# Waits between the chunks of indirect gathers and scatters on the GpSimd queue, in pass0, pass1 and scatter_pass

A Trainium2 kernel in raw Bass, reviewed for correctness before it was run.

## The reference

~~~python
import numpy as np
import jax
import jax.numpy as jnp
def _softmax(x, axis=-1):
    return jax.nn.softmax(x, axis=axis)
def _gelu(x):
    return jax.nn.gelu(x, approximate=True)
def _silu(x):
    return jax.nn.silu(x)
def _sigmoid(x):
    return jax.nn.sigmoid(x)
def _layernorm(x, axis=-1, eps=1e-05):
    m = jnp.mean(x, axis=axis, keepdims=True)
    v = jnp.var(x, axis=axis, keepdims=True)
    return (x - m) / jnp.sqrt(v + eps)
def _scatter_add(tgt, idx, src, axis=0):
    return tgt.at[idx].add(src)
def _segment_sum(src, seg, n):
    return jax.ops.segment_sum(src, seg, n)
kernel_name = 'mk_gnn_resnorm_d4_gnn_r8_0df0b2'
def setup_inputs(seed: int=0):
    np.random.seed(seed)
    _w = jnp.asarray
    def _rec_inputs():
        import jax
        import jax.numpy as jnp
        _gk = jax.random.key(seed)
        x = -0.0001006 + 1 * jax.random.normal(jax.random.fold_in(_gk, 1), (12500, 48), jnp.float32)
        src = jax.random.randint(jax.random.fold_in(_gk, 2), (400000,), 0, 12500, jnp.int32)
        dst = jax.random.randint(jax.random.fold_in(_gk, 3), (400000,), 0, 12500, jnp.int32)
        _o = jnp.argsort(dst, stable=True)
        src = src[_o]
        dst = dst[_o]
        edge_attr_32 = 0.000189758 + 1.00013 * jax.random.normal(jax.random.fold_in(_gk, 13), (400000, 32), jnp.float32)
        edge_attr_40 = jax.random.uniform(jax.random.fold_in(_gk, 14), (400000, 40), jnp.float32, 0.0, 1)
        edge_weight = jax.random.uniform(jax.random.fold_in(_gk, 16), (400000,), jnp.float32, 0.0, 6.99999)
        node_type_119 = jax.random.randint(jax.random.fold_in(_gk, 17), (12500,), 0, 119, jnp.int32)
        node_vec = jax.random.uniform(jax.random.fold_in(_gk, 18), (12500,), jnp.float32, 0.0, 1.49999)
        return (x, src, dst, edge_attr_32, edge_attr_40, edge_weight, node_type_119, node_vec)
    x, src, dst, edge_attr_32, edge_attr_40, edge_weight, node_type_119, node_vec = _rec_inputs()
    def _L0_gnn_setup():
        import jax, jax.numpy as jnp
        import numpy as np
        N_NODES = 12500
        key = jax.random.key(seed)
        k1, k2, k3, k4, k5, k6 = jax.random.split(key, 6)
        node_dim, edge_dim, hidden = (48, 32, 128)
        E = 200000
        x = jax.random.normal(k1, (N_NODES, node_dim), dtype=jnp.float32)
        edge_index = jax.random.randint(k2, (2, E), 0, N_NODES, dtype=jnp.int64)
        edge_attr = jax.random.normal(k3, (E, edge_dim), dtype=jnp.float32)
        in_dim = 2 * node_dim + edge_dim
        s1 = 1.0 / np.sqrt(in_dim)
        s2 = 1.0 / np.sqrt(hidden)
        W1 = jax.random.uniform(k4, (in_dim, hidden), minval=-s1, maxval=s1, dtype=jnp.float32)
        b1 = jax.random.uniform(k5, (hidden,), minval=-s1, maxval=s1, dtype=jnp.float32)
        W2 = jax.random.uniform(k6, (hidden, node_dim), minval=-s2, maxval=s2, dtype=jnp.float32)
        b2 = jnp.zeros((node_dim,), dtype=jnp.float32)
        return {'x': x, 'edge_index': edge_index, 'edge_attr': edge_attr, 'W1': W1, 'b1': b1, 'W2': W2, 'b2': b2}
    _L0_gnn_all = _L0_gnn_setup()
    _L0_gnn_in = {k: v for k, v in _L0_gnn_all.items() if k in ('W1', 'b1', 'W2', 'b2')}
    del _L0_gnn_all
    def _L1_gnn_setup():
        import jax, jax.numpy as jnp
        import numpy as np
        N_NODES = 6250
        N_EDGES = 200000
        D_IN = 48
        D_OUT = 48
        key = jax.random.key(seed)
        k1, k2, k3, k4 = jax.random.split(key, 4)
        features = jax.random.normal(k1, (N_NODES, D_IN), dtype=jnp.float32)
        src = jax.random.randint(k2, (N_EDGES,), 0, N_NODES, dtype=jnp.int64)
        dst = jax.random.randint(k3, (N_EDGES,), 0, N_NODES, dtype=jnp.int64)
        std = np.sqrt(2.0 / (D_IN + D_OUT))
        W = jax.random.normal(k4, (D_OUT, D_IN), dtype=jnp.float32) * std
        b = jnp.zeros((D_OUT,), dtype=jnp.float32)
        return {'features': features, 'src': src, 'dst': dst, 'W': W, 'b': b}
    _L1_gnn_all = _L1_gnn_setup()
    _L1_gnn_in = {k: v for k, v in _L1_gnn_all.items() if k in ('W', 'b')}
    del _L1_gnn_all
    def _L2_gnn_setup():
        import jax, jax.numpy as jnp
        import numpy as np
        N_NODES = 12500
        N_EDGES = 200000
        IN_F = 48
        OUT_F = 48
        key = jax.random.key(seed)
        k1, k2, k3, k4 = jax.random.split(key, 4)
        x = jax.random.normal(k1, (N_NODES, IN_F), dtype=jnp.float32)
        edge_index = jax.random.randint(k2, (2, N_EDGES), 0, N_NODES, dtype=jnp.int32)
        bound = 1.0 / np.sqrt(IN_F)
        W = jax.random.uniform(k3, (OUT_F, IN_F), minval=-bound, maxval=bound, dtype=jnp.float32)
        b = jax.random.uniform(k4, (OUT_F,), minval=-bound, maxval=bound, dtype=jnp.float32)
        return {'x': x, 'edge_index': edge_index, 'W': W, 'b': b}
    _L2_gnn_all = _L2_gnn_setup()
    _L2_gnn_in = {k: v for k, v in _L2_gnn_all.items() if k in ('W', 'b')}
    del _L2_gnn_all
    def _L3_gnn_setup():
        import jax, jax.numpy as jnp
        import numpy as np
        CUTOFF = 6.0
        LN_EPS = 1e-05
        key = jax.random.key(seed)
        ks = jax.random.split(key, 16)
        N, E, H, R, NEL, G = (6250, 100000, 48, 40, 119, 32)
        inp = {'h': jax.random.normal(ks[0], (N, H), jnp.float32), 'edge_index': jax.random.randint(ks[1], (2, E), 0, N, jnp.int64), 'edge_attr': jax.random.uniform(ks[2], (E, R), jnp.float32), 'distances': jax.random.uniform(ks[3], (E,), jnp.float32) * 7.0, 'atom_z': jax.random.randint(ks[4], (N,), 0, NEL, jnp.int64), 'node_mult': jax.random.uniform(ks[5], (N,), jnp.float32) + 0.5, 'batch': jnp.zeros((N,), jnp.int64), 'W1': jax.random.normal(ks[6], (H, R), jnp.float32) / np.sqrt(R), 'b1': jax.random.normal(ks[7], (H,), jnp.float32) * 0.01, 'W2': jax.random.normal(ks[8], (H, H), jnp.float32) / np.sqrt(H), 'b2': jax.random.normal(ks[9], (H,), jnp.float32) * 0.01, 'emb': jax.random.normal(ks[10], (NEL, G), jnp.float32) * 0.01, 'adaptW': jax.random.normal(ks[11], (G, G), jnp.float32) * 0.01, 'gamma': jnp.ones((H,), jnp.float32), 'beta': jnp.zeros((H,), jnp.float32)}
        return inp
    _L3_gnn_all = _L3_gnn_setup()
    _L3_gnn_in = {k: v for k, v in _L3_gnn_all.items() if k in ('W1', 'b1', 'W2', 'b2', 'emb', 'adaptW', 'gamma', 'beta')}
    del _L3_gnn_all
    return {'x': x, 'src': src, 'dst': dst, 'edge_attr_32': edge_attr_32, 'edge_attr_40': edge_attr_40, 'edge_weight': edge_weight, 'node_type_119': node_type_119, 'node_vec': node_vec, 'L0_gnn_W1': _L0_gnn_in['W1'], 'L0_gnn_b1': _L0_gnn_in['b1'], 'L0_gnn_W2': _L0_gnn_in['W2'], 'L0_gnn_b2': _L0_gnn_in['b2'], 'L1_gnn_W': _L1_gnn_in['W'], 'L1_gnn_b': _L1_gnn_in['b'], 'L2_gnn_W': _L2_gnn_in['W'], 'L2_gnn_b': _L2_gnn_in['b'], 'L3_gnn_W1': _L3_gnn_in['W1'], 'L3_gnn_b1': _L3_gnn_in['b1'], 'L3_gnn_W2': _L3_gnn_in['W2'], 'L3_gnn_b2': _L3_gnn_in['b2'], 'L3_gnn_emb': _L3_gnn_in['emb'], 'L3_gnn_adaptW': _L3_gnn_in['adaptW'], 'L3_gnn_gamma': _L3_gnn_in['gamma'], 'L3_gnn_beta': _L3_gnn_in['beta']}
def reference(x, src, dst, edge_attr_32, edge_attr_40, edge_weight, node_type_119, node_vec, L0_gnn_W1, L0_gnn_b1, L0_gnn_W2, L0_gnn_b2, L1_gnn_W, L1_gnn_b, L2_gnn_W, L2_gnn_b, L3_gnn_W1, L3_gnn_b1, L3_gnn_W2, L3_gnn_b2, L3_gnn_emb, L3_gnn_adaptW, L3_gnn_gamma, L3_gnn_beta):
    import jax
    import jax.numpy as jnp
    def _L0_gnn_ref(x, edge_index, edge_attr, W1, b1, W2, b2):
        import jax, jax.numpy as jnp
        import numpy as np
        N_NODES = 12500
        src, dst = (edge_index[0], edge_index[1])
        x_i = x[dst]
        x_j = x[src]
        tmp = jnp.concatenate([x_i, x_j, edge_attr], axis=1)
        h = jax.nn.relu(tmp @ W1 + b1)
        msg = h @ W2 + b2
        out = jax.ops.segment_sum(msg, dst, num_segments=N_NODES)
        return out
    def _L1_gnn_ref(features, src, dst, W, b):
        import jax, jax.numpy as jnp
        import numpy as np
        N_NODES = 6250
        N_EDGES = 200000
        D_IN = 48
        D_OUT = 48
        n = features.shape[0]
        ones = jnp.ones(src.shape[0], dtype=features.dtype)
        out_deg = jax.ops.segment_sum(ones, src, num_segments=n)
        in_deg = jax.ops.segment_sum(ones, dst, num_segments=n)
        ci = jax.lax.rsqrt(jnp.maximum(out_deg, 1.0))
        cj = jax.lax.rsqrt(jnp.maximum(in_deg, 1.0))
        msg = features[src] * ci[src][:, None]
        agg = jax.ops.segment_sum(msg, dst, num_segments=n) * cj[:, None]
        h = jnp.where(in_deg[:, None] > 0, agg, features)
        out = jax.nn.relu(h @ W.T + b)
        return out
    def _L2_gnn_ref(x, edge_index, W, b):
        import jax, jax.numpy as jnp
        import numpy as np
        N_NODES = 12500
        N_EDGES = 200000
        IN_F = 48
        OUT_F = 48
        row, col = (edge_index[0], edge_index[1])
        n = x.shape[0]
        deg = jnp.bincount(row, length=n).astype(x.dtype)
        deg_inv_sqrt = jnp.where(deg > 0, jax.lax.rsqrt(jnp.where(deg > 0, deg, 1.0)), 0.0)
        norm = deg_inv_sqrt[row] * deg_inv_sqrt[col]
        msg = norm[:, None] * x[col]
        agg = jax.ops.segment_sum(msg, row, num_segments=n)
        out = agg @ W.T + b
        return jax.nn.relu(out)
    def _L3_gnn_ref(h, edge_index, edge_attr, distances, atom_z, node_mult, batch, W1, b1, W2, b2, emb, adaptW, gamma, beta):
        import jax, jax.numpy as jnp
        import numpy as np
        CUTOFF = 6.0
        LN_EPS = 1e-05
        src, dst = (edge_index[0], edge_index[1])
        N = h.shape[0]
        gate = jax.nn.silu(edge_attr @ W1.T + b1) @ W2.T + b2
        ei = emb[atom_z[src]]
        ej = emb[atom_z[dst]]
        adapt_logit = jnp.sum(ei * (ej @ adaptW.T), axis=-1, keepdims=True)
        gate = gate + adapt_logit
        cw = jnp.where(distances < CUTOFF, 0.5 * (jnp.cos(jnp.pi * distances / CUTOFF) + 1.0), 0.0)
        mj = node_mult[dst]
        msg = gate * h[dst] * (cw * mj)[:, None]
        agg = jax.ops.segment_sum(msg, src, num_segments=N)
        tot = jax.ops.segment_sum(mj, src, num_segments=N)
        agg = agg / jnp.clip(tot, 1e-08, None)[:, None]
        x = h + agg
        mu = jnp.mean(x, axis=-1, keepdims=True)
        var = jnp.mean(jnp.square(x - mu), axis=-1, keepdims=True)
        return (x - mu) / jnp.sqrt(var + LN_EPS) * gamma + beta
    edge_index = jnp.stack([src, dst])
    batch0 = jnp.zeros((12500,), jnp.int32)
    x = _layernorm(x + _L0_gnn_ref(x, edge_index, edge_attr_32, L0_gnn_W1, L0_gnn_b1, L0_gnn_W2, L0_gnn_b2), axis=-1)
    x = _layernorm(x + _L1_gnn_ref(x, src, dst, L1_gnn_W, L1_gnn_b), axis=-1)
    x = _layernorm(x + _L2_gnn_ref(x, edge_index, L2_gnn_W, L2_gnn_b), axis=-1)
    x = _layernorm(x + _L3_gnn_ref(x, edge_index, edge_attr_40, edge_weight, node_type_119, node_vec, batch0, L3_gnn_W1, L3_gnn_b1, L3_gnn_W2, L3_gnn_b2, L3_gnn_emb, L3_gnn_adaptW, L3_gnn_gamma, L3_gnn_beta), axis=-1)
    return x
_drawn_inputs = setup_inputs
def setup_inputs(seed=0):
    import zlib
    import numpy as np
    out = dict(_drawn_inputs(seed))
    spreads = {'L0_gnn_b2': (0.0, 0.1),
     'L1_gnn_b': (0.0, 0.1),
     'L3_gnn_gamma': (1.0, 0.2),
     'L3_gnn_beta': (0.0, 0.1)}
    factors = {'edge_attr_40': 5.424,
     'edge_weight': 4.697,
     'node_vec': 7.341,
     'L3_gnn_b1': 64.0,
     'L3_gnn_b2': 64.0,
     'L3_gnn_emb': 64.0,
     'L3_gnn_adaptW': 64.0}
    for name, (base, spread) in spreads.items():
        noise = np.random.default_rng([zlib.crc32(name.encode()), seed]).standard_normal(out[name].shape)
        drawn = base * np.exp(spread * noise) if base else spread * noise
        out[name] = jnp.asarray(drawn.astype(out[name].dtype))
    for name, factor in factors.items():
        out[name] = (out[name] * factor).astype(out[name].dtype)
    return out
~~~

## The kernel before

This version passed the check below.

Parts that the change does not touch are left out, as marked.

~~~python
import concourse.bass as bass
from concourse import mybir
from concourse.alu_op_type import AluOpType as ALU
from contextlib import ExitStack
import math
F32, BF16, F16, I32, I16 = mybir.dt.float32, mybir.dt.bfloat16, mybir.dt.float16, mybir.dt.int32, mybir.dt.int16
ACT = mybir.ActivationFunctionType
AX = mybir.AxisListType.X
ds = bass.ds
P = 128
CT = 5
NCH = 5
GT = CT * NCH
WN = 32
SPLIT = 3
WK = SPLIT * WN
WD = 6
SC = 3
ST = SC * CT
DT = GT - ST
GE = GT * P
CE = CT * P
F = 48
H0 = 128
EA, EB = 32, 40
NTYPE, G = 119, 32
BW = H0 + G
YW = F + G
F2 = 2 * F
LOW = 4096.0
BUILT = 5
MW = F + 1
CUTOFF = 6.0
LN_EPS = 1e-5
BANK = 512
AHEAD = 3
ROUND_BIT = 512
GROUPS = (40, 28, 20, 15, 12, 10)
PARTS = len(GROUPS)
OW = MW + 1
RB = (10, 10, 10, 10)
LINE = 16
RT = sum(RB)
RUN = 10
# ... lines 45 to 80 left out
def gnn(nc, a, out):
    pl = Plan(*a["size"])
    N, E, NT, NG, NB, NP = pl.N, pl.E, pl.NT, pl.NG, pl.NB, pl.NP
    def dram(name, shape, dt=F32):
        return nc.dram_tensor(name, shape, dt, kind="Internal").ap()
# ... lines 86 to 103 left out
    with ctx:
        def sb(name, shape, dt=F32):
            return ctx.enter_context(nc.sbuf_tensor(name, shape, dt))
# ... lines 107 to 124 left out
        ps = ctx.enter_context(nc.psum_tensor("ps", [P, 8 * BANK], F32))
        with nc.sbuf_tensor("degrow", [1, NP], F32) as degrow:
# ... lines 127 to 131 left out
        with ExitStack() as dense:
            def tile(name, shape, dt):
                return dense.enter_context(nc.sbuf_tensor(name, shape, dt))
# ... lines 135 to 145 left out
class Stage:
# ... lines 147 to 155 left out
    def sb(self, name, shape, dt=F32):
        return self.ctx.enter_context(self.nc.sbuf_tensor(f"{self.name}_{name}", shape, dt))
    def sem(self, name):
        self.sems.append(self.nc.alloc_semaphore(f"{self.name}_{name}"))
# ... lines 160 to 162 left out
def prologue(nc, pl, a, d, r, ps):
    NT, NG, E, NB = pl.NT, pl.NG, pl.E, pl.NB
    M = NCH + 1
    CB, NC = pl.CB, pl.NC
    CN = CB * P
    KX = 65
    HALVES = [(0, (CB + 1) // 2), ((CB + 1) // 2, CB)]
# ... lines 170 to 379 left out
def pass0(nc, pl, a, d, r, ps):
    NG, NB, NT = pl.NG, pl.NB, pl.NT
# ... lines 382 to 386 left out
    KW = WN + EA
    SET = NCH * H0
    with Stage(nc, "l0") as s:
# ... lines 390 to 402 left out
        dcolf = s.sb("dcolf", [P, GT])
        slo = s.sb("slo", [P, GT], I32)
        shi = s.sb("shi", [P, GT], I32)
        slof = s.sb("slof", [P, GT], BF16)
        shif = s.sb("shif", [P, GT], BF16)
        hlo = s.sb("hlo", [P, NCH, CT, P], BF16)
        hhi = s.sb("hhi", [P, NCH, CT, NB], BF16)
        w_in, win_in, deg_out = s.sem("w_in"), s.sem("win_in"), s.sem("deg_out")
        sd_in = [s.sem(f"sd_in{c}") for c in range(NCH)]
        eat_in = s.sem("eat_in")
        dstb_in = s.sem("dstb_in")
        gat = [s.sem(f"gat{c}") for c in range(NCH)]
        est = [s.sem(f"est{c}") for c in range(NCH)]
        wz = s.sem("wz")
        count_ready = s.sem("count_ready")
        oht_ready = s.sem("oht_ready")
        pre_ready = s.sem("pre_ready")
        pre_added = s.sem("pre_added")
        hid_ready = s.sem("hid_ready")
        hid_free = s.sem("hid_free")
        ohe_ready = s.sem("ohe_ready")
        acc_ready = s.sem("acc_ready")
        acc_added = s.sem("acc_added")
        hs_ready = s.sem("hs_ready")
        hs_sum = s.sem("hs_sum")
        hist_free, hist_copied, hist_out, self_hist = (s.sem(k) for k in ("hist_free", "hist_copied", "hist_out", "self_hist"))
        sd_used = s.sem("sd_used")
        win_used = s.sem("win_used")
        self_nid, self_rel, self_sd = (s.sem(k) for k in ("self_nid", "self_rel", "self_sd"))
        block = s.block()
        @block.sync
        def _(sp):
            with sp.Fori(0, NG) as g:
                starts, rounds, before, _last = load_group(sp, "sp", pl, r, g)
                sp.wait_ge(sd_used, g + 1)
                sp.nop(nofuse=True)
                sp.dma_start(dstb[:, ds((g % 2) * GE, GE)], d["ids16"][0:1, ds(g * GE, GE)].to_broadcast([WN, GE])).then_inc(dstb_in, 16)
                for c in range(NCH):
                    t0 = g * GT + c * CT
                    sp.wait_ge(hid_ready, g * NCH + c + 1)
                    sp.nop(nofuse=True)
                    sp.dma_start(sd[:, chunk_cols(c), :], a["sd"][:, ds(t0, CT), :]).then_inc(sd_in[c], 16)
                sp.wait_ge(dstb_in, (g + 1) * 16)
                sp.wait_ge(wz, 1)
                sp.nop(nofuse=True)
                with sp.Fori(0, rounds) as k:
                    w = before + k
                    sp.wait_ge(win_used, w + 1)
                    sp.nop(nofuse=True)
                    for c in range(NCH):
                        sp.dma_start(rhs[0:WN, ds(rhs_set(w, k) * SET + c * H0, H0)],
                                     d["atab"][ds(window_at(nc, pl, starts[c], k), WN), :]).then_inc(win_in, 16)
                    sp.wait_ge(win_in, (w + 1) * 16 * NCH)
                    sp.nop(nofuse=True)
            sp.wait_ge(sd_used, NG + 1)
            sp.dma_start(dstb[:, (NG % 2) * GE:(NG % 2 + 1) * GE], d["ids16"][0:1, (NG - 1) * GE:NG * GE].to_broadcast([WN, GE])).then_inc(dstb_in, 16)
            sp.wait_ge(dstb_in, (NG + 1) * 16)
            with sp.Fori(NG - 1, NG) as g:
                _starts, _rounds, _before, last = load_group(sp, "sp", pl, r, g)
                sp.wait_ge(acc_added, last * (2 * NCH) + (2 * NCH + 1))
                sp.nop(nofuse=True)
            sp.dma_start(d["degs"].rearrange("(o b) p -> o (b p)", o=1), degrow[:, :]).then_inc(deg_out, 16)
            sp.wait_ge(deg_out, 16)
        @block.gpsimd
        def _(pool):
            with pool.Fori(0, NG) as g:
                for c in range(NCH):
                    pool.wait_ge(sd_in[c], (g + 1) * 16)
                    pool.wait_ge(hid_ready, g * NCH + c + 1)
                    pool.wait_ge(est[c], (g + 1) * 16)
                    pool.nop(nofuse=True)
                    if c:
                        pool.wait_ge(gat[c - 1], (g + 1) * 16 * CT)
                        pool.nop(nofuse=True)
                    for t in range(c * CT, (c + 1) * CT):
                        pool.indirect_dma_start(rows[:, t, :], None, d["btab"], bass.IndirectOffsetOnAxis(
                            ap=sd[:, t, 0:1], axis=0)).then_inc(gat[c], 16)
        @block.vector
        def _(dve):
            v = nc.vector
            v.memset(rhs[:, :], 0.0)
            v.memset(ones[:, :], 1.0).then_inc(wz, 1)
            v.tensor_copy(count_row, r["iota_row"][:, :]).then_inc(count_ready, 1)
            dve.wait_ge(count_ready, 1)
            dve.sem_inc(pre_added, 2)
            dve.sem_inc(acc_added, 1)
            dve.sem_inc(self_rel, 1)
            v.memset(hsrc, 0.0).then_inc(hist_free, 1)
            dve.sem_inc(hist_out, 16)
            dve.sem_inc(sd_used, 1)
            dve.sem_inc(ohe_ready, 1)
            def one_hot(g, c):
                v.tensor_tensor(lhs[0:WN, chunk_edges(c)], bc(nid[:, c:c + 1], [WN, CE]), dstb[:, ds((g % 2) * GE + c * CE, CE)], ALU.is_equal).then_inc(oht_ready, 1)
            def first_nodes(g):
                base = r["basef"][0:WN, ds(g, 1), :]
                v.tensor_scalar(nid[:, :], base.rearrange("p o c -> p (o c)"), r["iota_p"][0:WN, :], None, ALU.add).then_inc(self_nid, 1)
            first_nodes(0)
            dve.wait_ge(self_nid, 1)
            dve.wait_ge(dstb_in, 16)
            for c in range(AHEAD):
                one_hot(0, c)
            for part in range(PARTS):
              with dve.Fori(pl.begin[part], pl.begin[part] + GROUPS[part]) as g:
                starts, rounds, before, last = load_group(dve, "dve", pl, r, g)
                base = r["basef"][:, ds(g, 1), :]
                for c in range(NCH):
                    dve.wait_ge(sd_in[c], (g + 1) * 16)
                v.tensor_copy(dcolf[:, :], sd[:, :, 1]).then_inc(self_sd, 1)
                v.tensor_scalar(slo[:, :], sd[:, :, 0], 127, None, ALU.bitwise_and).then_inc(self_sd, 1)
                v.tensor_scalar(shi[:, :], sd[:, :, 0], 7, None, ALU.arith_shift_right).then_inc(self_sd, 1)
                dve.wait_ge(self_sd, g * 5 + 3)
                dve.sem_inc(sd_used, 1)
                dve.wait_ge(self_rel, before + g + 1)
                v.tensor_tensor(drel[:, :].rearrange("p (c t) -> p c t", t=CT), dcolf[:, :].rearrange("p (c t) -> p c t", t=CT),
                                bc(base.rearrange("p o c -> p c o"), [P, NCH, CT]), ALU.subtract).then_inc(self_rel, 1)
                v.tensor_copy(slof[:, :], slo[:, :]).then_inc(self_sd, 1)
                v.tensor_copy(shif[:, :], shi[:, :]).then_inc(self_sd, 1)
                def source_digits(c):
                    v.tensor_tensor(hlo[:, c, :, :], bc(count_row[:, None, :], [P, CT, P]),
                                    bc(slof[:, chunk_cols(c)].rearrange("p (t o) -> p t o", o=1), [P, CT, P]), ALU.is_equal)
                    v.tensor_tensor(hhi[:, c, :, :], bc(count_row[:, None, 0:NB], [P, CT, NB]),
                                    bc(shif[:, chunk_cols(c)].rearrange("p (t o) -> p t o", o=1), [P, CT, NB]), ALU.is_equal).then_inc(hs_ready, 1)
                def by_edge(steps, i):
                    dve.wait_ge(self_rel, steps)
                    dve.wait_ge(ohe_ready, i * 2 + 1)
                    v.tensor_tensor(ohe[:, :, :], bc(count_row[:, None, 0:WN], [P, GT, WN]),
                                    bc(drel[:, :].rearrange("p (t o) -> p t o", o=1), [P, GT, WN]), ALU.is_equal).then_inc(ohe_ready, 1)
                    dve.wait_ge(ohe_ready, i * 2 + 2)
                    v.tensor_copy(oheb[:, :, :, :].rearrange("p c t n -> p (c t) n"), ohe[:, :, :]).then_inc(ohe_ready, 1)
                with dve.Fori(0, rounds) as k:
                    w = before + k
                    n = w * NCH
                    made = n + g * AHEAD
                    dve.wait_ge(self_nid, w + g + 1)
                    for c in range(NCH):
                        if c + AHEAD < NCH:
                            one_hot(g, c + AHEAD)
                        dve.wait_ge(gat[c], (g + 1) * 16 * CT)
                        dve.wait_ge(pre_ready, n + c + 6)
                        v.tensor_tensor(rows[:, chunk_cols(c), 0:H0], rows[:, chunk_cols(c), 0:H0],
                                        pre[c % 2].rearrange("p (t h) -> p t h", h=H0), ALU.add).then_inc(pre_added, 1)
                        if c == NCH // 2:
                            by_edge(before + g + 2, w + before)
                    dve.wait_ge(oht_ready, made + NCH)
                    v.tensor_scalar(nid[:, :], nid[:, :], float(WN), None, ALU.add).then_inc(self_nid, 1)
# ... lines 548 to 656 left out
def epilogue0(nc, pl, a, d, r, ps):
    NB = pl.NB
# ... lines 659 to 834 left out
def pass1(nc, pl, a, d, r, ps):
    NG, NB, TT, HB = pl.NG, pl.NB, pl.TT, pl.HB
    MOST = max(pl.steps)
    ADDS = SC + DT
# ... lines 839 to 846 left out
    PB = BANK // NB
    totals = [ps[:, (4 + q // PB) * BANK + q % PB * NB:(4 + q // PB) * BANK + (q % PB + 1) * NB] for q in range(PARTS)]
    acc = r["acc"]
    LB = 4
    batches = [(b, min(LB, NB - b)) for b in range(0, NB, LB)]
    with Stage(nc, "l1") as s:
# ... lines 853 to 881 left out
        first_tile = s.sb("first_tile", [P, PARTS, NB])
        last_tile = s.sb("last_tile", [P, PARTS, NB])
        hist = s.sb("hist", [P, PARTS, CT * NB])
        begun = s.sb("begun", [MOST, PARTS, NB])
        block_no = s.sb("block_no", [MOST, PARTS, RT])
        blk = s.sb("blk", [MOST, PARTS, RT], I32)
        zero = s.sb("zero", [P, pl.ZT * OW])
        lone = s.sb("lone", [P, 2, LB, F])
        has_none = s.sb("has_none", [P, NB])
        tiles = s.sb("tiles", [P, PARTS, NB], I32)
        none_set, lone_made, lone_turned, lone_set = (s.sem(k) for k in ("none_set", "lone_made", "lone_turned", "lone_set"))
        hist_in, ids_in, ids_used = s.sem("hist_in"), s.sem("ids_in"), s.sem("ids_used")
        sd_in, group_done = s.sem("sd_in"), s.sem("group_done")
        gat = [s.sem(f"gat{c}") for c in range(SC)]
        zs, z_out = s.sem("zs"), s.sem("z_out")
        row_free, ohe_ready, acc_ready, acc_added = (s.sem(k) for k in ("row_free", "ohe_ready", "acc_ready", "acc_added"))
        ones_set, totals_ready, first_set, count_set = (s.sem(k) for k in ("ones_set", "totals_ready", "first_set", "count_set"))
        hot_ready, cum_ready, cum_read, rank_done = (s.sem(k) for k in ("hot_ready", "cum_ready", "cum_read", "rank_done"))
        okey_ready, built, taken, packed_ready = (s.sem(k) for k in ("okey_ready", "built", "taken", "packed_ready"))
        blk_ready, blk_out = s.sem("blk_ready"), s.sem("blk_out")
        self_id, self_key, self_shift, self_rank, self_prep, self_blk = (s.sem(k) for k in (
            "self_id", "self_key", "self_shift", "self_rank", "self_prep", "self_blk"))
        block = s.block()
        @block.sync
        def _(sp):
            with sp.Fori(0, NG) as g:
                sp.wait_ge(ids_used, g + 1)
                sp.nop(nofuse=True)
                sp.dma_start(ids[:, ds(g % 2, 1), :, :].rearrange("p o t k -> p (o t) k"), a["sd"][:, ds(g * GT, GT), :]).then_inc(ids_in, 16)
                sp.wait_ge(ids_in, (g + 1) * 16)
                sp.nop(nofuse=True)
                sp.wait_ge(group_done, g + 1)
                sp.nop(nofuse=True)
                sp.dma_start(sd[:, ds(g % 2, 1), :, :].rearrange("p o t k -> p (o t) k"), a["sd"][:, ds(g * GT, ST), :]).then_inc(sd_in, 16)
                sp.wait_ge(sd_in, (g + 1) * 16)
                sp.nop(nofuse=True)
            sp.wait_ge(blk_ready, RT + 1)
            for q, (step0, steps) in enumerate(zip(pl.step0, pl.steps)):
                sp.dma_start(d["blocks"][step0:step0 + steps, :], blk[0:steps, q, :]).then_inc(blk_out, 16)
            sp.wait_ge(blk_out, PARTS * 16)
        @block.scalar
        def _(act):
            order = d["order"].rearrange("(p t) f -> p (t f)", t=TT)
            KZ = pl.ZT * OW
            act.dma_start(hist[:, :, :], d["hist"]).then_inc(hist_in, 16)
            act.sem_inc(taken, 2)
            act.wait_ge(zs, 1)
            for q, (b, k) in enumerate(batches):
                act.wait_ge(lone_turned, q + 1)
                nc.scalar.activation(acc[0:F, b * P:(b + k) * P], turned[q % 2][:, 0:k * P], ACT.Copy).then_inc(lone_set, 1)
            with act.Fori(0, NG) as g:
                bodies, before, _last = load_bodies(act, "act", pl, r, g)
                act.dma_start(order[:, ds(g * KZ, KZ)], zero[:, :]).then_inc(z_out, 16)
                with act.Fori(0, bodies) as k:
                    w = before + k
                    for t in range(DT):
                        act.wait_ge(built, w * DT + t + 1 + BUILT)
                        if t == 0:
                            act.wait_ge(packed_ready, w + 1)
                        nc.scalar.activation(adj[:, :, t * WD:(t + 1) * WD].rearrange("p (h n) d -> p h n d", n=HB),
                                             pair[t % 2].rearrange("p h (n d) -> p h n d", d=WD), ACT.Copy).then_inc(taken, 1)
            act.wait_ge(z_out, NG * 16)
        @block.gpsimd
        def _(pool):
            def gather(g, slot, behind):
                pool.wait_ge(sd_in, (g + 1) * 16)
                pool.nop(nofuse=True)
                for c in range(SC):
                    if behind:
                        pool.wait_ge(gat[c], g * (16 * CT))
                        pool.nop(nofuse=True)
                    if c:
                        pool.wait_ge(gat[c - 1], (g + 1) * 16 * CT)
                        pool.nop(nofuse=True)
                    for t in range(c * CT, (c + 1) * CT):
                        pool.indirect_dma_start(rows[:, slot, t, :], None, d["y1"], bass.IndirectOffsetOnAxis(
                            ap=sd[:, slot, t, 0:1], axis=0)).then_inc(gat[c], 16)
            assert NG % 2 == 1
            with pool.Fori(0, 1) as g:
                gather(g, 0, False)
            with pool.Fori(0, NG // 2) as h:
                gather(2 * h + 1, 1, True)
                gather(2 * h + 2, 0, True)
        @block.vector
        def _(dve):
            v = nc.vector
            dve.sem_inc(ids_used, 2)
            dve.sem_inc(cum_read, 1)
            dve.sem_inc(self_shift, 1)
            v.memset(ones[:, :], 1.0).then_inc(ones_set, 1)
            v.memset(zero[:, :], 0.0).then_inc(zs, 1)
            v.tensor_scalar(has_none[:, :], r["indeg"][:, :], 0.0, None, ALU.is_le).then_inc(none_set, 1)
            v.tensor_scalar(earlier[:, :], r["iota_row"][:, :], r["iota_p"][:, :], None, ALU.is_gt)
            v.tensor_scalar(notearlier[:, :], r["iota_row"][:, :], r["iota_p"][:, :], None, ALU.is_le).then_inc(ones_set, 1)
            v.tensor_copy(count_row, r["iota_row"][:, :]).then_inc(count_set, 1)
            prep = links(dve, self_prep)
            v.memset(hacc, 0.0)
            v.memset(packed, 0.0)
            v.memset(r["uidx"][:, :], 0)
            prep(v.memset(blk[:, :, :], 0))
            prep(v.tensor_scalar(tile_p[:, :], r["iota_p"][:, :], float(RT), None, ALU.mult))
            prep(v.tensor_scalar(tile_no[:, :], r["iota_row"][:, 0:RT], tile_p[:, :], None, ALU.add))
            prep(v.tensor_scalar(base4[:, :, :], r["basef"][:, 0:NG, 0:SC], 4.0, None, ALU.mult))
            prep(v.tensor_scalar(r["dbase"][:, :, :], r["dbase"][:, :, :], 16.0, None, ALU.mult))
            for k in range(0, NB * WD, P):
                wide = min(P, NB * WD - k)
                prep(v.tensor_scalar(iota_key[:, k:k + wide], r["iota_row"][:, 0:wide], float(k + 1), None, ALU.add))
            done = 5 + -(-NB * WD // P)
            dve.wait_ge(totals_ready, 1)
            for q in range(PARTS):
                v.tensor_scalar(tiles[:, q, :], totals[q], float(P - 1), None, ALU.add).then_inc(self_prep, 1)
            dve.wait_ge(self_prep, done + PARTS)
            v.tensor_scalar(tiles[:, :, :], tiles[:, :, :], P.bit_length() - 1, None, ALU.arith_shift_right).then_inc(self_prep, 1)
            dve.wait_ge(self_prep, done + PARTS + 1)
            tilesf = prod[:, 0:2, :, :].rearrange("p c t b -> p (c t) b")[:, 0:PARTS, :]
            v.tensor_copy(tilesf, tiles[:, :, :]).then_inc(self_prep, 1)
            dve.wait_ge(self_prep, done + PARTS + 2)
            for q in range(PARTS):
                v.tensor_tensor_scan(last_tile[:, q, :], ones[:, 0:NB], tilesf[:, q, :], 0.0, ALU.mult, ALU.add).then_inc(self_prep, 1)
            dve.wait_ge(self_prep, done + 2 * PARTS + 2)
            v.tensor_tensor(first_tile[:, :, :], last_tile[:, :, :], tilesf, ALU.subtract).then_inc(self_prep, 1)
            dve.wait_ge(self_prep, done + 2 * PARTS + 3)
            for q in range(PARTS):
                v.tensor_scalar(last_tile[0:1, q, :], first_tile[0:1, q, :], float(P), float(pl.step0[q] * RT * P), ALU.mult, ALU.add).then_inc(first_set, 1)
            dve.wait_ge(count_set, 1)
            dve.sem_inc(acc_added, 1)
            dve.wait_ge(none_set, 1)
            for q, (b, k) in enumerate(batches):
                if q >= 2:
                    dve.wait_ge(lone_turned, q - 1)
                v.tensor_tensor(lone[:, q % 2, 0:k, :], r["x"][:, b:b + k, :], per_block(has_none[:, b:b + k], k), ALU.mult).then_inc(lone_made, 1)
            starts = [dve.alloc_register(f"dense{t}") for t in range(DT)]
            places = [dve.alloc_register(f"place_d{t}") for t in range(DT)]
            spots = [dve.alloc_register(f"place_s{c}") for c in range(SC)]
            step, left, over = (dve.alloc_register(f"window_{k}") for k in ("step", "left", "over"))
            for reg in places + spots:
                dve.reg_mov(reg, 0)
            def add_sums(w):
                dve.wait_ge(acc_ready, w + 1)
                at = [dve.snap(reg, min_val=0, max_val=pl.NP - WN) for reg in spots] + [dve.snap(reg, min_val=0, max_val=pl.ND * WD - WD) for reg in places]
                for i in range(ADDS):
                    dve.wait_ge(acc_added, w * ADDS + i + 1)
                    cols = acc[0:F, ds(at[i], WN)] if i < SC else acc[0:F2, ds(at[i], WD)]
                    more = hacc[:, i, :] if i < SC else packed[:, (i - SC) * WD:(i - SC + 1) * WD]
                    v.tensor_tensor(cols, cols, more, ALU.add).then_inc(acc_added, 1)
# ... lines 1027 to 1130 left out
        def _(pe):
# ... lines 1132 to 1154 left out
            def group(g, slot):
                bodies, before, _last = load_bodies(pe, "pe", pl, r, g)
                with pe.Fori(0, bodies) as k:
# ... lines 1158 to 1199 left out
                    for c in range(SC):
                        pe.wait_ge(gat[c], (g + 1) * 16 * CT)
                        for j in range(CT):
                            done = t_.matmul(hacc[:, c, :], rows[:, slot, c * CT + j, :], ohe[:, c * CT + j, :],
# ... lines 1204 to 1224 left out
def epilogue1(nc, pl, a, d, r, ps):
    NB = pl.NB
# ... lines 1227 to 1385 left out
def scatter_pass(nc, pl, a, d, r, ps, layer):
    NG, NB, NT, TT = pl.NG, pl.NB, pl.NT, pl.TT
    READ0 = GROUPS[0]
    gated = layer == 3
    EV = (CT + 1) // 2
    HE = EV * P
    pairs, singles, job0 = (GATES3 if gated else GATES2)
    JOBS = pairs + singles
    assert JOBS < READ0 and 2 * GATES2[0] + GATES2[1] == GATES3[2] and job0 + 2 * pairs + singles == (NG if gated else GATES3[2])
    EDGE = 32 if gated else 16
# ... lines 1396 to 1403 left out
    LW = MW if gated else YW
    SET = NCH * LW
# ... lines 1406 to 1409 left out
    WIDE = NB * MW
    agg = r["agg"]
    order = d["order"].rearrange("(p t) f -> p t f", t=TT)
    LAST = len(RB) - 1
    with Stage(nc, f"l{layer}") as s:
# ... lines 1415 to 1427 left out
        edge_in = s.sem("edge_in")
        sc = [s.sem(f"sc{c}") for c in range(NCH)]
        win_in = s.sem("win_in")
        win_used = s.sem("win_used")
# ... lines 1432 to 1474 left out
        def _(sp):
# ... lines 1476 to 1479 left out
                sp.dma_start(blk[:, ds(n % 2, 1), :, 0:RB[0]].rearrange("o q b k -> o (q b) k"), d["blocks"][ds(n, 1), :].rearrange("o (b k) -> o b k", k=RB[0])).then_inc(blk_in, 16)
                for b in range(len(RB)):
                    sp.wait_ge(red_ready, n * len(RB) + b + 1)
                    sp.nop(nofuse=True)
                    sp.dma_start(ordb[b][:, :, :], order[:, ds(n * RT + first[b], RB[b]), :]).then_inc(ord_in[b], 16)
            def load_edges(g):
                starts, rounds, before, _last = load_group(sp, "sp", pl, r, g)
                sp.wait_ge(group_done, g + 1)
                sp.nop(nofuse=True)
                sp.dma_start(dstb[:, ds((g % 2) * GE, GE)], d["ids16"][0:1, ds(g * GE, GE)].to_broadcast([WK, GE])).then_inc(ids_in, 16)
                with sp.Fori(0, rounds) as k:
                    w = before + k
                    sp.wait_ge(win_used, w + 1)
                    sp.nop(nofuse=True)
                    for c in range(NCH):
                        sp.dma_start(win[:, ds((w % 2) * SET + c * LW, LW)], table[ds(window_at(nc, pl, starts[c], k), WN), :, :].rearrange("n q f -> q n f")).then_inc(win_in, 16)
                    sp.wait_ge(win_in, (w + 1) * 16 * NCH)
                    sp.nop(nofuse=True)
                if gated:
                    sp.dma_start(dist[:, ds(g % 2, 1), :].rearrange("p o t -> p (o t)"), a["dist"][:, ds(g * GT, GT)]).then_inc(edge_in, 16)
                    sp.dma_start(gin[:, ds(g % 2, 1), :, :].rearrange("p o t f -> p (o t f)"), d["gates"][:, ds(g * GT, GT), :].rearrange("p t f -> p (t f)")).then_inc(edge_in, 16)
                else:
                    sp.dma_start(esr[:, ds(g % 2, 1), :, :].rearrange("p o t f -> p (o t f)"), d["esrc"][:, ds(g * GT, GT), :].rearrange("p t f -> p (t f)")).then_inc(edge_in, 16)
                sp.wait_ge(ids_in, (g + 1) * 16)
                sp.nop(nofuse=True)
                sp.wait_ge(edge_in, (g + 1) * EDGE)
                sp.nop(nofuse=True)
            def load_features(g, many):
                for j in range(many):
                    for c in range(NCH):
                        sp.wait_ge(z_ready, item0(g, many) + (j * NCH + c + 1 if many == 2 else NCH + c + 1))
                        sp.nop(nofuse=True)
                        sp.dma_start(eat[:, j, c, :], a["ea40P"][:, ds(job(g, many, j) * (NCH * HE) + c * HE, HE)]).then_inc(ea_in[j][c], 16)
            for begin, end, many in spans:
                with sp.Fori(begin, end) as g:
                    load_edges(g)
                    load_features(g, many)
            with sp.Fori(JOBS, READ0) as g:
                load_edges(g)
            for h in range(2):
                sp.wait_ge(made_out[h], stores(h) * 16 + 16)
            for part in range(1, PARTS):
                begin = pl.begin[part]
                with sp.Fori(begin, begin + 1) as g:
                    load_edges(g)
                    for c in range(NCH):
                        sp.wait_ge(sc[c], begin * CT * 16)
                    load_order(g - READ0)
                with sp.Fori(begin + 1, begin + GROUPS[part]) as g:
                    load_edges(g)
                    load_order(g - READ0)
            for c in range(NCH):
                sp.wait_ge(sc[c], NG * CT * 16)
            with sp.Fori(NG - READ0, pl.NS) as n:
                load_order(n)
        @block.gpsimd
        def _(pool):
            pool.memset(w1[:, :], 0.0)
            pool.memset(w2[:, :], 0.0)
            if gated:
                pool.memset(six[:, :], CUTOFF)
                pool.memset(half[:, :], 0.5)
                pool.memset(minus_half_pi[:, :], -math.pi / 2)
            pool.memset(sil[:, :, :], 1.0).then_inc(weights_set, 1)
            pool.wait_ge(zeros_set, 1)
            with pool.Fori(0, NG) as g:
                for c in range(NCH):
                    pool.wait_ge(u_ready, g * NCH + c + 1)
                    if gated:
                        pool.wait_ge(look_taken, g * NCH + c + 1)
                    pool.nop(nofuse=True)
                    if c:
                        pool.wait_ge(sc[c - 1], (g + 1) * 16 * CT)
                        pool.nop(nofuse=True)
                    for t in range(c * CT, (c + 1) * CT):
                        pool.indirect_dma_start(d["order"], bass.IndirectOffsetOnAxis(ap=uring[:, t:t + 1], axis=0),
                                                msg[:, t, :], None).then_inc(sc[c], 16)
            for c in range(NCH):
                pool.wait_ge(sc[c], NG * CT * 16)
        @block.vector
        def _(dve):
            v = nc.vector
            dve.sem_inc(group_done, 2)
            dve.sem_inc(self_nid, 1)
            dve.sem_inc(agg_added, RT + 2)
            dve.sem_inc(blk_in, 16)
            v.memset(zero[:, :], 0.0)
            if gated:
                v.memset(gate[:, :, :], 1.0)
            else:
                dve.sem_inc(logit_made, 1)
                v.memset(msg[:, :, :], 0.0)
            v.tensor_copy(count_row, r["iota_row"][:, :]).then_inc(count_set, 1)
            for q in range(SPLIT):
                v.tensor_scalar(in_win[q * WN:(q + 1) * WN, :], r["iota_p"][q * WN:(q + 1) * WN, :], float(-q * WN), None, ALU.add)
            for c in range(NCH):
                link = v.memset(look[c], 0.0)
            link.then_inc(count_set, 1)
            dve.wait_ge(count_set, 2)
            dve.sem_inc(zeros_set, 1)
            def block_digits(n, b):
                lo = ordb[b][:, :, MW:OW]
                dve.wait_ge(ord_in[b], (n + 1) * 16)
                v.tensor_tensor(ohs[b][:, :, :], bc(count_row[:, None, :], [P, RB[b], P]), bc(lo, [P, RB[b], P]), ALU.is_equal).then_inc(ohs_ready, 1)
            def block_sums(n, b):
                if b == 0:
                    dve.wait_ge(blk_in, (n + 2) * 16)
                    dve.wait_ge(agg_zero, 4)
                places = load_places(dve, "place", pl, r, blk, n, first[b], RB[b])
                dve.wait_ge(red_ready, n * len(RB) + b + 1 + len(RB))
                for k in range(RB[b]):
                    nth = first[b] + k
                    dve.wait_ge(agg_added, n * RT + nth + (RT + 1 if nth else RT + 2))
                    cols = agg[:, ds(places[k] + (nth % 2) * WIDE, MW)]
                    v.tensor_tensor(cols, cols, red[b % 2][:, k * MW:(k + 1) * MW], ALU.add).then_inc(agg_added, 1)
            def group(g, reading, late, head):
                n = g - READ0
                _starts, rounds, before, last = load_group(dve, "dve", pl, r, g)
                dve.wait_ge(self_nid, before + g + 1)
                v.tensor_scalar(nid[:, :], r["basef"][0:WK, ds(g, 1), :].rearrange("p o c -> p (o c)"), in_win[:, :], None, ALU.add).then_inc(self_nid, 1)
                if gated:
                    mine = ds(g * GT, GT)
                    dve.wait_ge(cut_made, g + 1)
                    slot = ds(g % 2, 1)
                    v.scalar_tensor_tensor(cwg[:, :], under[:, slot, :].rearrange("p o t -> p (o t)"), 0.0,
                                           cut[:, slot, :].rearrange("p o t -> p (o t)"), ALU.is_gt, ALU.mult).then_inc(self_coef, 1)
                    dve.wait_ge(self_coef, g + 1)
                    v.tensor_tensor(cwa[:, :], cwg[:, :], r["adapt"][:, mine], ALU.mult).then_inc(coef_ready, 1)
                with dve.Fori(0, rounds) as k:
                    w = before + k
                    m = w * NCH
                    dve.wait_ge(self_nid, w + g + 2)
                    dve.wait_ge(ids_in, (g + 1) * 16)
                    for c in range(NCH):
                        dve.wait_ge(look_ready, m + c + 1)
                        v.tensor_tensor(oht[:, chunk_edges(c)], bc(nid[:, c:c + 1], [WK, CE]), dstb[:, ds((g % 2) * GE + c * CE, CE)], ALU.is_equal).then_inc(oht_ready, 1)
                    dve.wait_ge(oht_ready, m + NCH)
                    v.tensor_scalar(nid[:, :], nid[:, :], float(WN), None, ALU.add).then_inc(self_nid, 1)
                if gated and not reading:
                    dve.wait_ge(edge_in, (g + 1) * EDGE)
                    dve.wait_ge(coef_ready, g + 1)
                    v.tensor_tensor(gate[:, :, 0:F], gin[:, ds(g % 2, 1), :, :].rearrange("p o t f -> p (o t) f"),
                                    bc(cwg[:, :].rearrange("p (t o) -> p t o", o=1), [P, GT, F]), ALU.mult).then_inc(self_gate, 1)
                    dve.wait_ge(self_gate, g + 1)
                    v.tensor_tensor(gate[:, :, 0:F], gate[:, :, 0:F], bc(cwa[:, :].rearrange("p (t o) -> p t o", o=1), [P, GT, F]), ALU.add).then_inc(gate_ready, NCH)
# ... lines 1625 to 1739 left out
        def _(act):
# ... lines 1741 to 1784 left out
            def group(g, head, reading, end, many):
# ... lines 1786 to 1791 left out
                def begin(c):
                    if not head:
                        act.wait_ge(sc[c], g * (CT * 16))
                    cols = ds(g * GT + c * CT, CT)
                    if not gated:
# ... lines 1797 to 1831 left out
def epilogue2(nc, pl, a, d, r, ps):
    NB = pl.NB
# ... lines 1834 to 1983 left out
def epilogue3(nc, pl, a, d, r, ps, out):
    NB, N = pl.NB, pl.N
# ... lines 1986 to 2145 left out
def kernel(**inputs):
# ... lines 2147 to 2169 left out
    a = {k: nc.dram_tensor(f"in_{k}", v.shape, mybir.dt.from_np(v.dtype), kind="ExternalInput").ap()
         for k, v in arrays.items()}
    a["size"] = (n, e)
    out = nc.dram_tensor("out_0", (n, F), F32, kind="ExternalOutput").ap()
# ... lines 2174 to 2177 left out
~~~

## The change

In three passes the GpSimd queue issues indirect DMAs in chunks of CT = 5, and it holds each chunk back until the previous one is far enough along. The new threshold lets a chunk start when four of the previous chunk's five transfers are counted, instead of all five. Descriptor generation for the next chunk then overlaps the tail of the last transfer. Consumers keep their own waits on the full count of each chunk.

~~~diff
--- before.py
+++ after.py
@@ -471,9 +471,9 @@
                     pool.wait_ge(hid_ready, g * NCH + c + 1)
                     pool.wait_ge(est[c], (g + 1) * 16)
                     pool.nop(nofuse=True)
                     if c:
-                        pool.wait_ge(gat[c - 1], (g + 1) * 16 * CT)
+                        pool.wait_ge(gat[c - 1], g * (16 * CT) + 16 * (CT - 1))
                         pool.nop(nofuse=True)
                     for t in range(c * CT, (c + 1) * CT):
                         pool.indirect_dma_start(rows[:, t, :], None, d["btab"], bass.IndirectOffsetOnAxis(
                             ap=sd[:, t, 0:1], axis=0)).then_inc(gat[c], 16)
@@ -950,9 +950,9 @@
                     if behind:
                         pool.wait_ge(gat[c], g * (16 * CT))
                         pool.nop(nofuse=True)
                     if c:
-                        pool.wait_ge(gat[c - 1], (g + 1) * 16 * CT)
+                        pool.wait_ge(gat[c - 1], g * (16 * CT) + 16 * (CT - 1))
                         pool.nop(nofuse=True)
                     for t in range(c * CT, (c + 1) * CT):
                         pool.indirect_dma_start(rows[:, slot, t, :], None, d["y1"], bass.IndirectOffsetOnAxis(
                             ap=sd[:, slot, t, 0:1], axis=0)).then_inc(gat[c], 16)
@@ -1548,9 +1548,9 @@
                     if gated:
                         pool.wait_ge(look_taken, g * NCH + c + 1)
                     pool.nop(nofuse=True)
                     if c:
-                        pool.wait_ge(sc[c - 1], (g + 1) * 16 * CT)
+                        pool.wait_ge(sc[c - 1], g * (16 * CT) + 16 * (CT - 1))
                         pool.nop(nofuse=True)
                     for t in range(c * CT, (c + 1) * CT):
                         pool.indirect_dma_start(d["order"], bass.IndirectOffsetOnAxis(ap=uring[:, t:t + 1], axis=0),
                                                 msg[:, t, :], None).then_inc(sc[c], 16)
~~~

## The check

The check is the build for the chip, then a run in the instruction-level simulator with its race detector on. The run must end, and the outputs must be finite and agree with the reference within bounds. The ways it can end:

A. it passes
B. a data race: two accesses to the same memory (SBUF, PSUM or DRAM) that nothing orders, a PSUM bank conflict among them
C. a semaphore race: a wait that different increments can meet, or an increment or clear that is not ordered with a wait and can change what the wait sees
D. deadlock or hang: instructions wait on each other for ever, whether the build finds the cycle, the simulator stops, or the run times out
E. NaN or inf turns up in an output or on the way
F. wrong values: finite, but they differ from the reference by more than the check allows
G. a read of memory that was never written or still holds another tile's data, or an access out of bounds
H. the build refuses the kernel: no space, an operand or instruction that the hardware rules do not allow, or a check of the builder such as low-precision accumulation
I. the chip stops the program with an error

## The review, before the run

**What changed.** Three GpSimd waits fall from `(g + 1) * 16 * CT` to `g * (16 * CT) + 16 * (CT - 1)`. With CT = 5, the threshold in trip g goes from 80g + 80 to 80g + 64. Increments, buffers, shapes and arithmetic are untouched.

**Data consumers of the gathers.**
- In pass0 the vector engine waits `dve.wait_ge(gat[c], (g + 1) * 16 * CT)` before it adds `pre` into `rows`. That is the full count, per chunk.
- In pass1 the PE waits the same full count on each `gat[c]` before the matmul on `rows[:, slot, ...]`.
- Neither consumer relied on the queue's own chain for its chunk.

**Reuse of rows and sd.**
- In pass0 the next gather into chunk c waits for `hid_ready` at g * NCH + c + 1. The sync engine needs `hid_ready` at 5 for c = 4 in trip 0, before that chunk's `sd` is loaded, and the vector engine waits for every `sd_in[c]` before its work on the group, so the semaphore must be primed to 5. The value for chunk c in trip g + 1 then means that chunk c of trip g has been consumed. That follows the vector engine's full wait on `gat[c]`.
- In pass1, `if behind: pool.wait_ge(gat[c], g * (16 * CT))` requires all earlier transfers on that semaphore. The reload of `sd` waits on `group_done`.

**Scatter pass.**
- `act.wait_ge(sc[c], g * (CT * 16))` precedes each chunk's new message work.
- The sync engine waits each `sc[c]` in full before `load_order`, and the queue waits each in full at its end.
- Five scatters into `d["order"]` were already unordered among themselves, so their rows must be distinct. 400000 edges make 3125 tiles and exactly 125 groups of 25, so there are no padding edges to share a row. A sixth transfer in flight adds no new kind of overlap.

**Hang.** The new thresholds are lower than the old ones and reachable from DMAs already issued. No cycle is added.

**Queue depth.** Within a group there can now be six transfers in flight instead of five. At a group boundary chunk 0 never waited for the last chunk, so about ten were already allowed. One more should not exhaust the descriptor ring.

**Semaphore counts: the place of least trust.**
- Take pass0, g = 0, c = 1. Five gathers have been issued back to back, each with `.then_inc(gat[0], 16)` and no wait between them. The queue now waits for `gat[0] >= 64`, while 80 is on its way.
- Any four of the five increments meet that wait. On the chip, 64 single engine increments spread over all five also meet it.
- The Trainium skill's DMA page says that transfers issued on the same queue are not ordered in completion. It also says that a shared semaphore's intermediate value does not tell which bytes have landed. So 64 does not mean "gathers 0 to 3 are done".
- At 80 the wait had only one possible set of increments, because nothing else on `gat[0]` could yet be issued. At 64 it has several. The same holds for `gat[c - 1]` in pass1 and `sc[c - 1]` in scatter_pass.
- No data hangs on this wait, so values should be right. The check, however, runs a race detector that also judges semaphores, and this wait is ambiguous in itself.
- The DMA waits shown elsewhere avoid this shape. `win_in` and `edge_in` are waited at full totals, `z_out` only at NG * 16, and `sd_in[c]` and `ea_in[j][c]` have a semaphore per chunk.

**What would clear it.** If the detector takes transfers of one software queue as finishing in issue order, 64 names the first four and the version passes. Nothing in the kernel shows that assumption in use.

**Numerics, layout, build.** These are unchanged from a version that passed. The threshold is still an affine expression in the loop register.

Chances: A 22%, B 4%, C 69%, D 1%, E 0.5%, F 1%, G 1%, H 1%, I 0.5%.

Forecast: C

## The result

The version failed with a semaphore race.

~~~text
SemaphoreRace: Pool (I-1024) waits for semaphore $110 l0_gat0 >= 64, which can be met by Pool (I-1000) (incremented it to 16), Pool (I-1003) (incremented it to 32), Pool (I-1006) (incremented it to 48), Pool (I-1009) (incremented it to 64) and also by Pool (I-1003) (incremented it to 32), Pool (I-1006) (incremented it to 48), Pool (I-1009) (incremented it to 64), Pool (I-1012) (incremented it to 80): on hardware the wait may pass after either.
~~~

## The repair

A later version passed the same check. Against the failing version:

~~~diff
--- before.py
+++ after.py
@@ -465,22 +465,22 @@
             sp.wait_ge(deg_out, 16)
         @block.gpsimd
         def _(pool):
             with pool.Fori(0, NG) as g:
                 for c in range(NCH):
                     pool.wait_ge(sd_in[c], (g + 1) * 16)
                     pool.wait_ge(hid_ready, g * NCH + c + 1)
                     pool.wait_ge(est[c], (g + 1) * 16)
                     pool.nop(nofuse=True)
-                    if c:
-                        pool.wait_ge(gat[c - 1], g * (16 * CT) + 16 * (CT - 1))
-                        pool.nop(nofuse=True)
                     for t in range(c * CT, (c + 1) * CT):
+                        if c and t == c * CT + 1:
+                            pool.wait_ge(gat[c - 1], (g + 1) * 16 * CT)
+                            pool.nop(nofuse=True)
                         pool.indirect_dma_start(rows[:, t, :], None, d["btab"], bass.IndirectOffsetOnAxis(
                             ap=sd[:, t, 0:1], axis=0)).then_inc(gat[c], 16)
         @block.vector
         def _(dve):
             v = nc.vector
             v.memset(rhs[:, :], 0.0)
             v.memset(ones[:, :], 1.0).then_inc(wz, 1)
             v.tensor_copy(count_row, r["iota_row"][:, :]).then_inc(count_ready, 1)
             dve.wait_ge(count_ready, 1)
@@ -944,22 +944,22 @@
         @block.gpsimd
         def _(pool):
             def gather(g, slot, behind):
                 pool.wait_ge(sd_in, (g + 1) * 16)
                 pool.nop(nofuse=True)
                 for c in range(SC):
                     if behind:
                         pool.wait_ge(gat[c], g * (16 * CT))
                         pool.nop(nofuse=True)
-                    if c:
-                        pool.wait_ge(gat[c - 1], g * (16 * CT) + 16 * (CT - 1))
-                        pool.nop(nofuse=True)
                     for t in range(c * CT, (c + 1) * CT):
+                        if c and t == c * CT + 1:
+                            pool.wait_ge(gat[c - 1], (g + 1) * 16 * CT)
+                            pool.nop(nofuse=True)
                         pool.indirect_dma_start(rows[:, slot, t, :], None, d["y1"], bass.IndirectOffsetOnAxis(
                             ap=sd[:, slot, t, 0:1], axis=0)).then_inc(gat[c], 16)
             assert NG % 2 == 1
             with pool.Fori(0, 1) as g:
                 gather(g, 0, False)
             with pool.Fori(0, NG // 2) as h:
                 gather(2 * h + 1, 1, True)
                 gather(2 * h + 2, 0, True)
         @block.vector
@@ -1542,22 +1542,22 @@
                 pool.memset(minus_half_pi[:, :], -math.pi / 2)
             pool.memset(sil[:, :, :], 1.0).then_inc(weights_set, 1)
             pool.wait_ge(zeros_set, 1)
             with pool.Fori(0, NG) as g:
                 for c in range(NCH):
                     pool.wait_ge(u_ready, g * NCH + c + 1)
                     if gated:
                         pool.wait_ge(look_taken, g * NCH + c + 1)
                     pool.nop(nofuse=True)
-                    if c:
-                        pool.wait_ge(sc[c - 1], g * (16 * CT) + 16 * (CT - 1))
-                        pool.nop(nofuse=True)
                     for t in range(c * CT, (c + 1) * CT):
+                        if c and t == c * CT + 1:
+                            pool.wait_ge(sc[c - 1], (g + 1) * 16 * CT)
+                            pool.nop(nofuse=True)
                         pool.indirect_dma_start(d["order"], bass.IndirectOffsetOnAxis(ap=uring[:, t:t + 1], axis=0),
                                                 msg[:, t, :], None).then_inc(sc[c], 16)
             for c in range(NCH):
                 pool.wait_ge(sc[c], NG * CT * 16)
         @block.vector
         def _(dve):
             v = nc.vector
             dve.sem_inc(group_done, 2)
             dve.sem_inc(self_nid, 1)
~~~

## Which parts matter

Each of these was run through the same check:

- only the part of the repair at lines 474 to 478 (from `if c:`) of the failing version: failed with a semaphore race, as before
- only the part of the repair at lines 953 to 957 (from `if c:`) of the failing version: failed with a semaphore race, as before
- only the part of the repair at lines 1551 to 1555 (from `if c:`) of the failing version: failed with a semaphore race, as before
- the repair without its part at lines 474 to 478 (from `if c:`) of the failing version: failed with a semaphore race, as before
- the repair without its part at lines 953 to 957 (from `if c:`) of the failing version: failed with a semaphore race, as before
- the repair without its part at lines 1551 to 1555 (from `if c:`) of the failing version: failed with a semaphore race ("SemaphoreRace: Pool (I-16150) waits for semaphore $102 l2_sc0 >= 64, which can be met by Pool (I-16128) (incremented it to 16), Pool (I-16131) (incremented it to 32), Pool (I-16134) (incremented it to 48), Pool (I-16137) (incremented it to 64) and also by Pool (I-16131) (incremented it to 32), Pool (I-16134) (incremented it to 48), Pool (I-16137) (incremented it to 64), Pool (I-16140) (incremented it to 80): on hardware the wait may pass after either.")

## Why

**The fault.** The three changed lines ask for a partial count of a semaphore that five transfers share. The first is `pool.wait_ge(gat[c - 1], g * (16 * CT) + 16 * (CT - 1))` in pass0. Pass1 has the same line, and scatter_pass has it with `sc`.

With CT = 5, a chunk issues five indirect DMAs, each with `.then_inc(gat[c], 16)` and no wait among them. Chunk c of trip g therefore takes its semaphore from 80g to 80g + 80. The new wait stands at 80g + 64.

**How the message arises.**
- The message names `l0_gat0 >= 64`. In the GpSimd loop that semaphore is waited on only when c = 1, and 80g + 64 = 64 gives g = 0. This is the start of chunk 1 in the first trip of pass0.
- I-1000, I-1003, I-1006, I-1009 and I-1012 are named with the values 16, 32, 48, 64 and 80. They are the five gathers of chunk 0, and all are issued before the wait.
- In the order the message lists, the first four reach 64. If the first gather is late, the last four also add up to 64. The tool lists both sets.
- Nothing in the code says which gather may still be unfinished when the wait passes, so the detector rejects the wait.

The Trainium skill's page on DMA bandwidth and descriptors agrees. It says that transfers on one queue are not ordered in completion, and that an intermediate semaphore value does not tell which bytes have landed.

At the old threshold of 80g + 80 the wait had a single answer. All five must be done, and no sixth increment of that semaphore can exist yet, because the next one is issued later by the same queue.

**What the repair does.** It restores `(g + 1) * 16 * CT` and moves the wait into the inner loop under `if c and t == c * CT + 1`. One transfer of chunk c is issued first. Then the queue waits for the whole previous chunk.

- The threshold removes the fault. The version before the change had it at the old place and passed.
- The new position is not needed for correctness. It keeps some overlap, namely one transfer of the next chunk beside the tail of the previous one.
- That early transfer increments `gat[c]`, not `gat[c - 1]`, so it cannot help to meet the wait.

This cures the fault. The wait again means one definite event, and no check is bypassed.

**Which parts matter.** All three places are needed. Each part alone failed with a semaphore race, and so did the repair without any one of them. Without the scatter_pass part the message names `l2_sc0 >= 64`, with five increments to 16 through 80. That is the same arithmetic in trip 0 of the layer-2 scatter.

**What stays open.** For the other part runs only the kind of failure is shown, so which semaphore each one names is not printed. Layer 3 runs the same scatter_pass code, but no message from it is shown. Whether the check would also have found a data fault behind the partial wait is not shown.

## On a chip

On a chip the wait can pass with any of the five transfers unfinished, which rests on the skill page about DMA bandwidth and descriptors. In the code printed, the consumers in pass0 and pass1 and the order reads in scatter_pass wait for full counts of their own, so no wrong data is shown to follow. As far as the printed code shows, the wait then only paces the queue, and whether the looser pacing does harm is not shown.

## The review in hindsight

The forecast was right. The deciding step was to set the increments already issued against the threshold: "Any four of the five increments meet that wait." The review then separated this from the data question ("No data hangs on this wait") and still judged the wait as ambiguous in itself. It also gave the reason the old value was sound: at 80 there was "only one possible set of increments".

The one condition it left open, that the detector might treat a software queue as finishing in issue order, is answered by the message, which lists a set without I-1000.

One flaw lies in the queue-depth paragraph: "there can now be six transfers in flight instead of five". The wait before chunk c covers only `gat[c - 1]`. A late transfer of chunk c - 2 is held by no later chunk wait in the trip. With one late transfer per chunk, chunk 4 could be issued beside four of them, nine in all. If 64 is made up of single engine increments, more than one transfer of a chunk may be unfinished. This did not affect the forecast.

## What to carry to other kernels

When a change lowers a wait on a semaphore that several DMAs in flight share, count the increments that can already have been issued at that point. If they exceed the threshold and nothing orders their completions, different sets of transfers can meet the wait, and the check can report a semaphore race even where no data is seen to depend on it. To gain overlap, keep the full count and move the wait later in the issue order, as the repair does, after checking that the transfers issued ahead of it neither increment that semaphore nor need the data or buffers it guards; or give each transfer its own semaphore as the skill page advises (not run here). Apply the fix at every copy of the pattern: here, leaving any one of three still failed.
